# Moving the steady groups' rank matmuls on TensorE, and the first placement step on VectorE, to the next quarter of the slot

A Trainium2 kernel in raw Bass, reviewed for correctness before it was run.

## The reference

~~~python
import numpy as np
import jax
import jax.numpy as jnp
def _softmax(x, axis=-1):
    return jax.nn.softmax(x, axis=axis)
def _gelu(x):
    return jax.nn.gelu(x, approximate=True)
def _silu(x):
    return jax.nn.silu(x)
def _sigmoid(x):
    return jax.nn.sigmoid(x)
def _layernorm(x, axis=-1, eps=1e-05):
    m = jnp.mean(x, axis=axis, keepdims=True)
    v = jnp.var(x, axis=axis, keepdims=True)
    return (x - m) / jnp.sqrt(v + eps)
def _scatter_add(tgt, idx, src, axis=0):
    return tgt.at[idx].add(src)
def _segment_sum(src, seg, n):
    return jax.ops.segment_sum(src, seg, n)
kernel_name = 'mk_sandwich_d1_jaxref_r4_72d827'
def setup_inputs(seed: int=0):
    np.random.seed(seed)
    _w = jnp.asarray
    def _L0_attn_setup():
        import jax, jax.numpy as jnp
        import numpy as np
        D_MODEL = 256
        NUM_HEADS = 16
        D_H = D_MODEL // NUM_HEADS
        BATCH, SEQ = (4, 512)
        key = jax.random.key(seed)
        kx, kq, kk, kv, ko = jax.random.split(key, 5)
        sigma = (2.0 / (D_MODEL + D_MODEL)) ** 0.5
        def trunc(k):
            return jax.random.truncated_normal(k, -3.0, 3.0, (D_MODEL, D_MODEL), dtype=jnp.float32) * sigma
        return {'x': jax.random.normal(kx, (BATCH, SEQ, D_MODEL), dtype=jnp.float32), 'Wq': trunc(kq), 'Wk': trunc(kk), 'Wv': trunc(kv), 'Wo': trunc(ko)}
    _L0_attn_in = _L0_attn_setup()
    def _L0_ffn_setup():
        import jax, jax.numpy as jnp
        import numpy as np
        ALPHA = 1.702
        LIMIT = 7.0
        TOP_K = 2
        key = jax.random.key(seed)
        ks = jax.random.split(key, 4)
        B, S, H, E, I = (2, 256, 256, 8, 512)
        return {'hidden_states': jax.random.normal(ks[0], (B, S, H), jnp.float32), 'router_weight': jax.random.normal(ks[1], (E, H), jnp.float32), 'router_bias': jnp.zeros((E,), jnp.float32), 'gate_up_proj': jax.random.normal(ks[2], (E, H, 2 * I), jnp.float32) * 0.02, 'gate_up_bias': jnp.zeros((E, 2 * I), jnp.float32), 'down_proj': jax.random.normal(ks[3], (E, I, H), jnp.float32) * 0.02, 'down_bias': jnp.zeros((E, H), jnp.float32)}
    _L0_ffn_in = _L0_ffn_setup()
    _d = {'L0_attn_x': _L0_attn_in['x'], 'L0_attn_Wq': _L0_attn_in['Wq'], 'L0_attn_Wk': _L0_attn_in['Wk'], 'L0_attn_Wv': _L0_attn_in['Wv'], 'L0_attn_Wo': _L0_attn_in['Wo'], 'L0_ffn_router_weight': _L0_ffn_in['router_weight'], 'L0_ffn_router_bias': _L0_ffn_in['router_bias'], 'L0_ffn_gate_up_proj': _L0_ffn_in['gate_up_proj'], 'L0_ffn_gate_up_bias': _L0_ffn_in['gate_up_bias'], 'L0_ffn_down_proj': _L0_ffn_in['down_proj'], 'L0_ffn_down_bias': _L0_ffn_in['down_bias']}
    _x0 = _d['L0_attn_x']
    _d['L0_attn_x'] = jax.random.normal(jax.random.fold_in(jax.random.key(seed), 1), (8, 1024, 256), dtype=_x0.dtype)
    del _x0
    return _d
def reference(L0_attn_x, L0_attn_Wq, L0_attn_Wk, L0_attn_Wv, L0_attn_Wo, L0_ffn_router_weight, L0_ffn_router_bias, L0_ffn_gate_up_proj, L0_ffn_gate_up_bias, L0_ffn_down_proj, L0_ffn_down_bias):
    def _L0_attn_ref(x, Wq, Wk, Wv, Wo):
        import jax, jax.numpy as jnp
        import numpy as np
        D_MODEL = 256
        NUM_HEADS = 16
        D_H = D_MODEL // NUM_HEADS
        BATCH, SEQ = (4, 512)
        B, S, D = x.shape
        H, Dh = (NUM_HEADS, D_H)
        q = jnp.einsum('oi,bsi->bso', Wq, x)
        k = jnp.einsum('oi,bsi->bso', Wk, x)
        v = jnp.einsum('oi,bsi->bso', Wv, x)
        q = q.reshape(B, S, H, Dh).transpose(0, 2, 1, 3)
        k = k.reshape(B, S, H, Dh).transpose(0, 2, 1, 3)
        v = v.reshape(B, S, H, Dh).transpose(0, 2, 1, 3)
        scale = 1.0 / jnp.sqrt(jnp.asarray(Dh, dtype=x.dtype))
        score = jnp.einsum('bhnd,bhmd->bhnm', q, k) * scale
        causal = jnp.tril(jnp.ones((S, S), dtype=bool))
        score = jnp.where(causal, score, -jnp.inf)
        attn = jax.nn.softmax(score, axis=-1)
        out = jnp.einsum('bhnm,bhmd->bhnd', attn, v)
        out = out.transpose(0, 2, 1, 3).reshape(B, S, D)
        return jnp.einsum('oi,bsi->bso', Wo, out)
    def _L0_ffn_ref(hidden_states, router_weight, router_bias, gate_up_proj, gate_up_bias, down_proj, down_bias):
        import jax, jax.numpy as jnp
        import numpy as np
        ALPHA = 1.702
        LIMIT = 7.0
        TOP_K = 2
        B, S, H = hidden_states.shape
        E, _, two_I = gate_up_proj.shape
        I = two_I // 2
        flat = hidden_states.reshape(B * S, H)
        logits = flat @ router_weight.T + router_bias
        scores = jax.nn.softmax(logits, axis=-1)
        topk_w, topk_idx = jax.lax.top_k(scores, TOP_K)
        gu = jnp.einsum('th,ehn->ten', flat, gate_up_proj) + gate_up_bias
        gate = jnp.minimum(gu[..., :I], LIMIT)
        up = jnp.clip(gu[..., I:], -LIMIT, LIMIT)
        glu = gate * jax.nn.sigmoid(gate * ALPHA)
        act = (up + 1.0) * glu
        down = jnp.einsum('tei,eih->teh', act, down_proj) + down_bias
        gathered = jnp.take_along_axis(down, topk_idx[:, :, None], axis=1)
        out = (gathered * topk_w[:, :, None]).sum(axis=1)
        return out.reshape(B, S, H)
    x = L0_attn_x
    x = x + _layernorm(_L0_attn_ref(_layernorm(x, axis=-1), L0_attn_Wq, L0_attn_Wk, L0_attn_Wv, L0_attn_Wo), axis=-1)
    x = x + _layernorm(_L0_ffn_ref(_layernorm(x, axis=-1), L0_ffn_router_weight, L0_ffn_router_bias, L0_ffn_gate_up_proj, L0_ffn_gate_up_bias, L0_ffn_down_proj, L0_ffn_down_bias), axis=-1)
    return x
_drawn_inputs = setup_inputs
def setup_inputs(seed=0):
    import zlib
    import numpy as np
    out = dict(_drawn_inputs(seed))
    spreads = {'L0_ffn_router_bias': (0.0, 0.486),
     'L0_ffn_gate_up_bias': (0.0, 0.1),
     'L0_ffn_down_bias': (0.0, 0.1)}
    factors = {}
    for name, (base, spread) in spreads.items():
        noise = np.random.default_rng([zlib.crc32(name.encode()), seed]).standard_normal(out[name].shape)
        drawn = base * np.exp(spread * noise) if base else spread * noise
        out[name] = jnp.asarray(drawn.astype(out[name].dtype))
    for name, factor in factors.items():
        out[name] = (out[name] * factor).astype(out[name].dtype)
    return out
~~~

## The kernel before

This version passed the check below.

Parts that the change does not touch are left out, as marked.

~~~python
from contextlib import ExitStack
import concourse.bass as bass
from concourse import mybir
ALU = mybir.AluOpType
ACT = mybir.ActivationFunctionType
AX = mybir.AxisListType
F32 = mybir.dt.float32
BF16 = mybir.dt.bfloat16
I32 = mybir.dt.int32
U32 = mybir.dt.uint32
P = 128
QUAD = 32
B, S, D = 8, 1024, 256
T = B * S
H, DH = 16, 16
KT = D // P
HALF = 512
NB = HALF // P
SB = S // P
PARTS = 3
E, I = 8, 512
TOPK = 2
KI = I // P
EPS = 1e-5
SCALE = DH ** -0.5
ALPHA, LIMIT = 1.702, 7.0
MASKED = -1.0e30
ROWS = 6 * DH
ROWS_M = ROWS + 2
ROW = D + 5
REGION = T + P
TILES = T * TOPK // P + E - 1
DUMMY = E * REGION
SPARE = 14
ENTRIES = TILES + 6
RX, WX = 4, 4
BESIDE = 47
ENDING = 4
# ... lines 39 to 48 left out
def combine_stage(sem, acc, x1, x1_in, out, free, small):
    STEPS, SHARED = 2 * B, 2 * B - 3
    LOADED = [range(0, 1), range(1, 2)] + [range(n, n + 2) for n in range(2, STEPS, 2)]
# ... lines 52 to 122 left out
def attention_layer(nc, x, wq_t, wk_t, wv_t, wo_t, router_t, router_bias, qk_parts, v_aug, o_t, rden, x1, xs, acc, consts, ident_b, after,
                    constants_in, kept, expert_weights, w_dn_in, biases_in, gate_up, arena, x1_all, x1_in, load_x1, out):
    HEADS, QUADS = B * H, B * H // 4
    SETS, AHEAD = 3, 19
    BEGIN = -AHEAD
    EXPC = [(j, q0 := max(j * P, bank * HALF), (bank + 1) * HALF - q0)
            for bank in range(2) for j in range(SB) if j * P < (bank + 1) * HALF]
    NM = NE = len(EXPC)
    BLOCKS = [(i, k0, min(HALF, (i + 1) * P - k0)) for i in range(SB) for k0 in range(0, (i + 1) * P, HALF)]
    MAXC = []
    for c in range(NM):
        MAXC.append(next(block for block in BLOCKS if block[2] == EXPC[(c + BEGIN + 1) % NE][2] and block not in MAXC))
    FIRST = sum(q0 < HALF for j, q0, w in EXPC)
    RS, RE, RP, RJ = 3, 3, 16, 4
    LOWEST = -3.0e38
    DIAGONAL = [c for c, (j, q0, w) in enumerate(EXPC) if q0 == j * P]
    ND = len(DIAGONAL)
    PAIRS, PER = T // 256, 4
    WIDE = 2 * P
    EARLY = 4
    A_AT = [BEGIN - 22 + 3 * a for a in range(EARLY)] + [BEGIN - 9, BEGIN - 2] + [NE * (a - 6) - 4 for a in range(6, PAIRS)]
    V_AT = [BEGIN - 8 + a for a in range(EARLY)] + [start + 6 for start in A_AT[EARLY:]]
    FIRST_EVEN = 6
    LATE = PAIRS - PER
    C_AT = [NE * (r + 4) + 3 for r in range(LATE)] + [NE * QUADS + d for d in (3, 8, 26, 30)]
    GROUPS = [range(PER * b, PER * b + PER) for b in range(B - 2)] + [range(r, r + 2) for r in range(LATE - PER, PAIRS, 2)]
    G_AT = [C_AT[pairs[-1]] for pairs in GROUPS]
    SCATTERS = [(n, k) for n, pairs in enumerate(GROUPS) for k in range(len(pairs) * 2 * TOPK)]
    STEADY = range(B - 2)
    EVEN = [30 + d for turn in range(0, 4 * NE, NE) for d in (turn, turn + 6, turn + 7, turn + 9, turn + 10)]
    S_AT = [G_AT[n] + (30 + k if n == B - 3 else EVEN[k] if n in STEADY else 27 + (n > B - 2) + k) for n, k in SCATTERS]
    LATE_TABLE_AT = G_AT[-1] + 28
    TABLE_AT, CLEAR_AT = G_AT[B - 3] + 29, max(S_AT) + 4
    TILE_AT = [NE * QUADS + 1 + 2 * n for n in range(BESIDE)]
    SLOTS = range(A_AT[0] - 6, TILE_AT[-1] + 2)
    MOMENTS = [(r, k) for slot, k, r in sorted((C_AT[r] + 3 + (7 if r < LATE else 6) * k, k, r) for r in range(PAIRS) for k in range(2))]
    def groups_due(steady, late, slot, slack=0):
        return [n for n, start in enumerate(G_AT) if start + (steady if n in STEADY else late + slack * (n > B - 2)) == slot]
    def rows_due(steady, quick, late, slot):
# ... lines 162 to 164 left out
    LOADS = 12
    NEVER = SLOTS.stop + NE * QUADS
    Q_STORES = 4
# ... lines 168 to 170 left out
    with ExitStack() as ctx:
        def sb(name, shape, dt=F32):
            return ctx.enter_context(nc.sbuf_tensor(name, shape, dt))
        def sem(name):
            return ctx.enter_context(nc.semaphore(name))
# ... lines 176 to 248 left out
        REST = ENTRIES - BESIDE
# ... lines 250 to 266 left out
        weight = sb("weight", [P, RX])
        place = sb("place", [P, TILES + RX], I32)
        place_now = sb("place_now", [P, 2], I32)
        ps_s = ctx.enter_context(nc.psum_tensor("ps_s", [P, RS, HALF], F32))
        ps_e = ctx.enter_context(nc.psum_tensor("ps_e", [P, RE, HALF], F32))
        ps_o = ctx.enter_context(nc.psum_tensor("ps_o", [P, HALF], F32))
        ps_w = ctx.enter_context(nc.psum_tensor("ps_w", [P, HALF], F32))
# ... lines 274 to 531 left out
        def _(pool):
# ... lines 533 to 544 left out
            def add(n, u, others, own=None):
# ... lines 546 to 549 left out
                pool.wait_ge(placed, n + 1)
                pool.tensor_tensor(place_now[:, u:u + 1], place[:, bass.ds(n, 1)], consts["zero"].bitcast(I32), ALU.add).then_inc(place_ready, 1)
                pool.wait_ge(place_ready, n + 1)
                if own is not None:
# ... lines 554 to 651 left out
        def _(dve):
# ... lines 653 to 689 left out
            def choose(n, q):
# ... lines 691 to 708 left out
                elif q == 2:
                    dve.wait_ge(g_hot, n + 1)
                    dve.tensor_tensor(sels[tiles][:, 0:tiles], hot[:, 0:tiles, 0], hot[:, 0:tiles, 1], ALU.add).then_inc(g_sel, 1)
            def place(n, q):
                half, first, tiles = ring_of(n)
                rows = slice(first, first + tiles)
# ... lines 715 to 735 left out
                elif q == 3:
                    dve.tensor_copy(mine[:, :, D + 2:D + 4], at_f[:, 0:tiles])
                    dve.tensor_scalar(mine[:, :, D + 4], consts["place"][:, first:first + tiles], float(b * S), None, ALU.add)
                    dve.wait_ge(g_rtotal, n + 1)
                    dve.tensor_tensor(mine[:, :, D:D + 2], ex[:, 0:tiles, 0:TOPK],
# ... lines 741 to 808 left out
                    numbers(0, BESIDE)
            def late_table(q):
                if q == 0:
                    dve.wait_ge(g_base, len(GROUPS))
                    dve.tensor_copy(zero_at[:], base).then_inc(zero_at_ready, 1)
                    mark.on(dve.tensor_tensor(count[:], base, consts["region"], ALU.subtract))
                    mark.on(dve.tensor_tensor(shift_n[:], done[:, 1:E + 1], done[:, 0:E], ALU.subtract))
                    mark.on(dve.tensor_scalar(first_at[:], done[:, 0:1], float(P), None, ALU.mult))
                elif q == 1:
                    mark.wait(dve)
                    mark.on(dve.tensor_tensor(above[:], count[:].unsqueeze(2).broadcast_to([P, E, T // P]),
                                              consts["tile_at"][:, 0:T // P].unsqueeze(1).broadcast_to([P, E, T // P]), ALU.is_gt))
                elif q == 2:
                    mark.wait(dve)
                    mark.on(dve.reduce_sum(n_tiles[:], above[:], AX.X))
                elif q == 3:
                    mark.wait(dve)
                    mark.on(dve.tensor_tensor(n_tiles[:], n_tiles[:], done[:, 0:E], ALU.subtract))
                    mark.wait(dve)
                    mark.on(dve.tensor_tensor(upto[:], n_tiles[:].unsqueeze(1).broadcast_to([P, E, E]),
                                              consts["not_after"].rearrange("p (e f) -> p e f", f=E), ALU.mult))
                    mark.on(dve.tensor_tensor(shift_n[:], shift_n[:], n_tiles[:], ALU.subtract))
                elif q == 4:
                    mark.wait(dve)
                    mark.on(dve.reduce_sum(ends[:], upto[:], AX.X))
                    mark.on(dve.tensor_scalar(step[:], shift_n[:], float(P), float(REGION), ALU.mult, ALU.add))
                elif q == 5:
                    mark.wait(dve)
                    dve.wait_ge(pv_done, QUADS * NE)
                    mark.on(dve.tensor_tensor(past, ends[:].unsqueeze(1).broadcast_to([P, REST, E]),
                                              consts["tile"][:, 0:REST].unsqueeze(2).broadcast_to([P, REST, E]), ALU.is_le))
                elif q == 6:
                    mark.wait(dve)
                    mark.on(dve.tensor_tensor(moved, past, step[:].unsqueeze(1).broadcast_to([P, REST, E]), ALU.mult))
                elif q == 7:
                    mark.wait(dve)
                    mark.on(dve.reduce_sum(entry[:, 1, BESIDE:], past, AX.X))
                elif q == 8:
                    mark.on(dve.reduce_sum(entry[:, 0, BESIDE:], moved, AX.X))
                elif q == 9:
                    mark.wait(dve)
                    mark.on(dve.scalar_tensor_tensor(table[:, 0, BESIDE:], entry[:, 0, BESIDE:], first_at[:], consts["tile_at"][:, 0:REST], ALU.add, ALU.add))
                elif q == 10:
                    numbers(BESIDE, ENTRIES)
            def numbers(first, end):
                rest_of, before = slice(first + 1, end), slice(first, end - 1)
                mark.on(dve.tensor_scalar(minus_e[:, first:end], entry[:, 1, first:end], float(E - 1), -1.0, ALU.min, ALU.mult))
                mark.on(dve.tensor_scalar(table[:, 1, first:end], entry[:, 1, first:end], float(E - 1), None, ALU.min))
                mark.on(dve.tensor_copy(table[:, 2, first:first + 1], consts["landed"][:, first:first + 1]))
                mark.on(dve.tensor_tensor(same[:, 0, rest_of], entry[:, 1, rest_of], entry[:, 1, before], ALU.is_equal))
                mark.wait(dve)
                mark.on(dve.scalar_tensor_tensor(same[:, 1, rest_of], entry[:, 1, rest_of], E - 0.5, same[:, 0, rest_of], ALU.is_lt, ALU.mult))
                mark.wait(dve)
                mark.on(dve.scalar_tensor_tensor(table[:, 2, rest_of], same[:, 1, rest_of], -16.0, consts["landed"][:, rest_of], ALU.mult, ALU.add))
                mark.wait(dve)
                dve.sem_inc(tables, 1)
            for g in SLOTS:
                for a in due((BEGIN - 18, BEGIN - 16, BEGIN - 14, BEGIN - 12), 0, g):
                    dve.memset(vout_of(a + 2), 1.0).then_inc(v_ones, 1)
                for s in range(4):
                    m = (g - BEGIN) * 4 + s
                    if 0 <= m < HEADS * NM:
                        maximum(m)
                    n, c = divmod(g - BEGIN, NM)
                    if c == 0 and s == 0 and 1 <= n <= QUADS:
                        both_halves(n - 1)
                    if c == 1 and s == 0 and 1 <= n <= QUADS:
                        max_rows(n - 1)
                    if s == 0:
                        for r in rows_due(-6, -6, -15, g):
                            u = r % 2
                            dve.wait_ge(den_in[u], (r // 2 + 1) * 16)
                            dve.reciprocal(den[:, u], den[:, u]).then_inc(c_den, 1)
                        for r in rows_due(NEVER, -2, -4, g):
                            u = r % 2
                            dve.wait_ge(o_loads[u], (r // 2 + 1) * KT * 16)
                            dve.wait_ge(rd_loads[u], (r // 2 + 1) * KT * 16)
                            dve.wait_ge(c_on, r)
                            dve.tensor_tensor(o_in[:, u], o_in[:, u], rd_in[:, u], ALU.mult).then_inc(c_on, 1)
                        for r in rows_due(NEVER, 7, 7, g):
                            u = r % 2
                            dve.wait_ge(c_yn, r + 1)
                            dve.wait_ge(cx_in[u], (r // 2 + 1) * 16)
                            dve.wait_ge(x1_out[u], r // 2 * 16)
                            dve.wait_ge(c_hn, r - 1)
                            dve.wait_ge(c_x1, r)
                            dve.tensor_tensor(x1_sb[:, u], y[:, u], cx[:, u], ALU.add).then_inc(c_x1, 1)
                        for n in groups_due(19, 20, g):
                            choose(n, 0)
                    if s == 1:
                        for n in groups_due(22, 21, g):
                            choose(n, 1)
                        for n in groups_due(27, NEVER, g):
                            place(n, 0)
                        for a in pairs_due(-6, -16, g):
                            x_there(dve, a)
                            if a >= 1:
                                dve.wait_ge(a_agg, a)
                            for t in range(2):
                                last = dve.bn_stats(a_stats[:, t], x_of(a)[:, t])
                            last.then_inc(a_st, 1)
                        for r in due(C_AT, 3, g):
                            dve.wait_ge(c_raw, r + 1)
                            if r >= 1:
                                dve.wait_ge(c_agg, MOMENTS.index((r - 1, 0)) + 1)
                            for t in range(2):
                                last = dve.bn_stats(c_stats[:, 0, t], y[:, r % 2, t])
                            last.then_inc(c_st, 1)
                        for r in rows_due(10, 9, 9, g):
                            dve.wait_ge(c_x1, r + 1)
                            if r >= 1:
                                dve.wait_ge(c_agg, MOMENTS.index((r - 1, 1)) + 1)
                            for t in range(2):
                                last = dve.bn_stats(c_stats[:, 1, t], x1_sb[:, r % 2, t])
                            last.then_inc(c_st, 1)
                        for r in rows_due(17, 18, 18, g):
                            half, t = r // PER % 2, r % PER * 2
                            dve.wait_ge(c_lg, r + 1)
                            for c in range(t, t + 2):
                                last = dve.max(top[:, half, c], logits[:, half, c])
                            last.then_inc(c_top, 1)
                        for r in rows_due(18, 19, 19, g):
                            half, t = r // PER % 2, r % PER * 2
                            dve.wait_ge(c_top, r + 1)
                            for c in range(t, t + 2):
                                last = dve.max_index(top_at[:, half, c], top[:, half, c], logits[:, half, c])
                            last.then_inc(c_ix, 1)
                    if s == 2:
                        for a in due(A_AT, 4, g):
                            remainder(a, 1)
                        for n in groups_due(25, 22, g):
                            choose(n, 2)
                        for n in groups_due(27, 24, g, 1):
                            place(n, 1)
                        for n in groups_due(28, 25, g, 1):
                            place(n, 2)
                        for n in groups_due(29, 26, g, 1):
                            place(n, 3)
                    if s == 3:
                        for n in groups_due(NEVER, 23, g, 1):
                            place(n, 0)
                        for a in due(A_AT, 2, g):
                            remainder(a, 0)
                        for a in pairs_due(-5, -15, g):
                            u = a % 2
                            dve.wait_ge(a_st, a + 1)
                            if a >= 2:
                                dve.wait_ge(a_shifted, a - 1)
                            for t in range(2):
                                last = dve.bn_aggr(a_mv[:, u, t], a_stats[:, t])
                            last.then_inc(a_agg, 1)
                        for k, offsets in enumerate(((4, 3, 3), (10, 9, 9))):
                            for r in rows_due(*offsets, g):
                                u, n = r % 2, MOMENTS.index((r, k))
                                dve.wait_ge(c_st, n + 1)
                                if r >= 2:
                                    dve.wait_ge(c_shifted, MOMENTS.index((r - 2, k)) + 1)
                                for t in range(2):
                                    last = dve.bn_aggr(c_mv[:, k, u, t], c_stats[:, k, t])
                                last.then_inc(c_agg, 1)
                        for r in rows_due(16, 17, 17, g):
                            half, t = r // PER % 2, r % PER * 2
                            dve.wait_ge(c_r, r + 1)
                            dve.tensor_tensor(logits[:, half, t:t + 2], ps_w[:, 0:2 * E].rearrange("p (c e) -> p c e", e=E),
                                              bias_r[:].unsqueeze(1).broadcast_to([P, 2, E]), ALU.add).then_inc(c_lg, 1)
                early_table(g - TABLE_AT)
                late_table(g - LATE_TABLE_AT)
                if g == NE * (QUADS - 1) + 9:
                    dve.wait_ge(biases_in, 2 * 16)
                    dve.tensor_scalar(b_gu[:, :, KI:2 * KI], b_gu[:, :, KI:2 * KI], 1.0, None, ALU.add).then_inc(one_more, 1)
                if g == NE * QUADS:
                    dve.wait_ge(one_more, 1)
                    dve.wait_ge(tables, 1)
                    e = expert_of(0)
                    gate_rows(0, 0, e)
                    hidden(0, 0, e, first=True)
                for n in due(TILE_AT, 0, g):
                    gate_rows(n + 1, 1 - n % 2, expert_of(n + 1))
                for n in due(TILE_AT, 1, g):
                    hidden(n + 1, 1 - n % 2, expert_of(n + 1))
                    bias_rows(n, n % 2, expert_of(n))
            with dve.Fori(0, (TILES - ENDING - BESIDE) // 2) as i:
                n = i * 2 + BESIDE
                u, middle = BESIDE % 2, expert_of(n + 1)
                gate_rows(n + 1, 1 - u, middle)
                hidden(n + 1, 1 - u, middle)
                bias_rows(n, u, expert_of(n))
                last = expert_of(n + 2)
                gate_rows(n + 2, u, last)
                hidden(n + 2, u, last)
                bias_rows(n + 1, 1 - u, middle)
            for n in range(TILES - ENDING, TILES):
                if n + 1 < TILES:
                    gate_rows(n + 1, 1 - n % 2, expert_of(n + 1))
                    hidden(n + 1, 1 - n % 2, expert_of(n + 1))
                bias_rows(n, n % 2, expert_of(n))
            last_on_vector(dve)
        @block.scalar
        def _(act):
            act.preload_act_table(ACT.Exp)
            act.wait_ge(v_ones, 1)
            def exponential(g, s):
                quad, c = divmod(g, NE)
                j, q0, w = EXPC[c]
                n = g * 4 + s
                if s == 0 and g >= RP // 4:
                    act.wait_ge(pv_done, g - RP // 4 + 1)
                act.wait_ge(e_scores, n + 1)
                act.activation(pw[:, n % RP, 0:w], ps_e[:, n % RE, 0:w], ACT.Exp, scale=SCALE).then_inc(e_done, 1)
            def high(n):
                act.wait_ge(s_rmax, n + 1)
                if n >= 1:
                    act.wait_ge(rows_ps, n)
                act.activation(mpart[:, 0], rmax[:, n % 2].rearrange("p r i -> p (r i)"), ACT.Copy).then_inc(s_mhi, 1)
            def head_out(quad, k):
                act.wait_ge(pv_done, quad * NE + (FIRST if k == 0 else NE))
                if quad >= 1:
                    act.wait_ge(o_out[k], quad * 16)
                act.activation(ot[:, k], ps_o[:], ACT.Copy).then_inc(o_copied, 1)
            def first_part(a, m):
                u, n = a % 2, 2 * a + m
                bank = ps_s[:, m] if a < EARLY else ps_w[:]
                act.wait_ge(a_qk, n + 1)
                if m == 0 and a >= EARLY:
                    act.wait_ge(qk_out[u], a // 2 * Q_STORES * 16)
# ... lines 1034 to 1044 left out
            def settle(n, i, s):
                act.wait_ge(x_in[s], i * 16 + 16)
                act.activation(place[:, bass.ds(n, 1)], xin[:, s, D + 4:D + 5], ACT.Copy).then_inc(placed, 1)
                act.activation(apart[:, s], xin[:, s, D + 2:D + 4], ACT.Abs, bias=minus_e[:, bass.ds(n, 1)]).then_inc(apart_ready, 1)
                act.wait_ge(apart_ready, n + 1)
# ... lines 1050 to 1059 left out
            for g in SLOTS:
# ... lines 1061 to 1064 left out
                for s in range(4):
# ... lines 1066 to 1078 left out
                    if s == 2:
# ... lines 1080 to 1133 left out
                        for r in due(C_AT, 14, g):
# ... lines 1135 to 1137 left out
                            act.activation(h_t[:], ps_w[:].rearrange("p (k t) -> p k t", k=KT), ACT.Copy).then_inc(c_ht, 1)
                        for n in groups_due(20, 21, g):
                            tiles = len(GROUPS[n]) * 2
                            act.wait_ge(g_ex_in, n + 1)
# ... lines 1142 to 1194 left out
        def _(pe):
# ... lines 1196 to 1287 left out
                    elif a >= 2:
                        pe.wait_ge(a_vout, a - 1)
                for k in range(KT):
                    last = by_columns(bank[:, t * D:(t + 1) * D], xn_t_of(a)[:, k, t * P:(t + 1) * P], w_v[:, k],
                                      start=(k == 0), stop=(k == KT - 1))
                if t == 1:
                    last.then_inc(a_v, 1)
            def project(r, t):
                u = r % 2
                if t == 0:
                    bank_free()
                    used.append((c_raw, r + 1))
                if r == 0 and t == 0:
                    pe.wait_ge(c_weights_in, 48)
                if t == 0:
                    pe.wait_ge(c_on, r + 1)
                for k in range(KT):
                    last = by_columns(ps_w[:, t * D:(t + 1) * D], o_in[:, u, k, t * P:(t + 1) * P], w_o[:, k],
                                      start=(k == 0), stop=(k == KT - 1))
                if t == 1:
                    last.then_inc(c_w, 1)
            def turn_rows(r):
                bank_free()
                used.append((c_ht, r + 1))
                pe.wait_ge(c_hn, r + 1)
                b, t0 = r // PER, r % PER * 2
                for k in range(KT):
                    for t in range(2):
                        last = pe.transpose(ps_w[:, k * WIDE + t * P:k * WIDE + (t + 1) * P],
                                            h[:, b % 2, t0 + t, k * P:(k + 1) * P], consts["ident"])
                last.then_inc(c_tps, 1)
            def route(r, t):
                if t == 0:
                    pe.wait_ge(c_ht, r + 1)
                    bank_free()
                    used.append((c_lg, r + 1))
                for k in range(KT):
                    last = by_columns(ps_w[:, t * E:(t + 1) * E], h_t[:, k, t * P:(t + 1) * P], w_r[:, k],
                                      start=(k == 0), stop=(k == KT - 1))
                if t == 1:
                    last.then_inc(c_r, 1)
            def rank(n):
                tiles = len(GROUPS[n]) * 2
                sel = sels[tiles]
                bank_free()
                used.append((g_base, n + 1))
                pe.wait_ge(g_sel, n + 1)
                by_columns(ps_w[:, 0:(tiles + 1) * E], consts["before_b"], sel[:, 0:tiles + 1].rearrange("p c e -> p (c e)"), start=True, stop=False)
                for f in range(tiles):
                    last = by_columns(ps_w[:, (f + 1) * E:(tiles + 1) * E].rearrange("p (c e) -> p c e", e=E), consts["ones_b"],
                                      sel[:, f:f + 1].broadcast_to([P, tiles - f, E]), start=False, stop=(f == tiles - 1))
                last.then_inc(g_k, 1)
            def gate_or_up(n, i, w, u, half, first=False, later=False):
                mine = w_gu[w + 2 if later and w >= 2 else w]
                if not first:
                    pe.wait_ge(up_ready, n - 1)
                pe.wait_ge(xt_ready, n + 1)
                pe.wait_ge(w_in[w], i * 16 + 16)
                for m in range(half * KI, half * KI + KI):
                    for k in range(KT):
                        last = pe.matmul(ps_g[u][half][:, m % KI], mine[:, k, m * P:(m + 1) * P], x_t[:, u, k],
                                         start=(k == 0), stop=(k == KT - 1))
                last.then_inc(gu_ps, 1)
            def turn_tile(n, i, s, to=ps_x, settled=True):
                pe.wait_ge(x_in[s], i * 16 + 16)
                if settled:
                    pe.wait_ge(taken, n + 1)
                for k in range(KT):
                    last = pe.transpose(to[:, k], xin[:, s, k * P:(k + 1) * P], consts["ident"])
                last.then_inc(xt_ps, 1)
            def down_rows(n, u):
                e = pe.value_load(table[0:1, 1, bass.ds(n, 1)], min_val=0, max_val=E - 1)
                pe.wait_ge(act_ready, n + 1)
                for m in range(KI):
                    last = pe.matmul(ps_y[u][:, 0:D], act_h[:, u, m], w_dn[:, bass.ds(e, 1), m], start=(m == 0), stop=(m == KI - 1))
                last.then_inc(y_ps, 1)
            for g in SLOTS:
                if g == BEGIN:
                    pe.wait_ge(a_r1, 2 * EARLY)
                if g == -1:
                    pe.wait_ge(ones, SETS)
                    pe.wait_ge(a_vout, EARLY)
                for s in range(4):
                    m = (g - BEGIN) * 4 + s
                    if 0 <= m < HEADS * NM:
                        max_scores(m)
                    if 0 <= g + 1 < NE * QUADS:
                        exp_scores(g + 1, s)
                    if s == 0:
                        n, c = divmod(g - BEGIN, NM)
                        if c == 1 and 1 <= n <= QUADS:
                            max_rows(n - 1)
                        for n in groups_due(27, NEVER, g):
                            rank(n)
                        for a in due(A_AT, 4, g):
                            q_or_k(a, 1, (2, 3))
                    if s == 1:
                        for a in due(A_AT, 0, g):
                            turn_over(a)
                        for a in due(A_AT, 1, g):
                            q_or_k(a, 0, (0, 1))
                        for a in due(A_AT, 2, g):
                            q_or_k(a, 0, (2, 3))
                        for a in due(V_AT, 0, g):
                            values(a, 1)
                        for a in due(V_AT, -1, g):
                            values(a, 0)
                        for r in due(C_AT, 0, g):
                            project(r, 0)
                        for r in due(C_AT, 1, g):
                            project(r, 1)
                        for r in due(C_AT, 14, g):
                            turn_rows(r)
                        for r in rows_due(16, 17, 17, g):
                            route(r, 0)
                            route(r, 1)
                        for n in groups_due(NEVER, 23, g, 1):
                            rank(n)
                    if s == 2:
                        for a in due(A_AT, 3, g):
                            q_or_k(a, 1, (0, 1))
                        if 0 < g <= NE * QUADS and apart_of(g - 1) == 2:
                            weigh(g - 1, 0, 2)
                if g == NE * (QUADS - 1) + 9:
                    pe.wait_ge(s_cmax, HEADS * NM)
                    pe.wait_ge(rows_sb, QUADS)
                    for n in range(2):
                        turn_tile(n, 0, n, first_x[n], settled=False)
                for half in due((NE * QUADS - 1, NE * QUADS), 0, g):
                    gate_or_up(0, 0, 0, 0, half, first=True)
                if 0 < g <= NE * QUADS:
                    weigh(g - 1, apart_of(g - 1) - 1, apart_of(g - 1))
                for n in due(TILE_AT, 0, g):
                    if n == 0:
                        pe.wait_ge(e_done, NE * QUADS * 4)
                    gate_or_up(n + 1, (n + 1) // WX, (n + 1) % WX, 1 - n % 2, 0, first=(n == 0), later=(n + 1 >= BESIDE))
                    turn_tile(n + 2, (n + 2) // RX, (n + 2) % RX, settled=(n + 2 >= BESIDE))
                for n in due(TILE_AT, 1, g):
                    if n == 0:
                        pe.wait_ge(tables, 1)
                        pe.wait_ge(w_dn_in, E * 16)
                        pe.wait_ge(o_copied, 2 * QUADS)
                    gate_or_up(n + 1, (n + 1) // WX, (n + 1) % WX, 1 - n % 2, 1, first=(n == 0), later=(n + 1 >= BESIDE))
                    down_rows(n, n % 2)
            pe.wait_ge(tables, 2)
            with pe.Fori(0, (TILES - ENDING - BESIDE) // RX) as i:
                for s in range(RX):
                    n, u = i * RX + (BESIDE + s), (BESIDE + s) % 2
                    gate_or_up(n + 1, i + (BESIDE + s + 1) // WX, (BESIDE + s + 1) % WX, 1 - u, 0, later=True)
                    turn_tile(n + 2, i + (BESIDE + s + 2) // RX, (BESIDE + s + 2) % RX)
                    gate_or_up(n + 1, i + (BESIDE + s + 1) // WX, (BESIDE + s + 1) % WX, 1 - u, 1, later=True)
                    down_rows(n, u)
            for n in range(TILES - ENDING, TILES):
                u = n % 2
                if n + 1 < TILES:
                    gate_or_up(n + 1, (n + 1) // WX, (n + 1) % WX, 1 - u, 0, later=True)
                if n + 2 < TILES:
                    turn_tile(n + 2, (n + 2) // RX, (n + 2) % RX)
                if n + 1 < TILES:
                    gate_or_up(n + 1, (n + 1) // WX, (n + 1) % WX, 1 - u, 1, later=True)
                down_rows(n, u)
def ffn_attention_kernel(nc, x, wq_t, wk_t, wv_t, wo_t, router_t, router_bias, gate_up, gate_up_bias, down, down_bias,
                         const32, const16, out):
    def scratch(name, shape, dt=F32):
        return nc.dram_tensor(name, shape, dt, kind="Internal").ap()
    qk_parts = scratch("qk_parts", [B, 2, 2, PARTS, P, S], BF16)
    v_aug = scratch("v_aug", [B, 4, P, SB, 4, 2 * DH])
    o_t = scratch("o_t", [B * H // 4, P, S])
    rden = scratch("rden", [T // 256, H, 256])
    x1 = scratch("x1", [T, D])
    xs = scratch("xs", [DUMMY + SPARE * P, ROW])
    acc = scratch("acc", [T + P, D])
    with ExitStack() as ctx:
        def sb(name, shape, dt=F32):
            return ctx.enter_context(nc.sbuf_tensor(name, shape, dt))
        c32 = sb("c32", list(const32.shape))
        c16 = sb("c16", list(const16.shape), BF16)
        minus_e = sb("minus_e", [P, ENTRIES])
        base = sb("base", [P, E])
        table = sb("table", [P, 3, ENTRIES], I32)
        space = sb("space", [P, E * KI * D + E * D + E * 2 * KI])
        w_dn = space[:, 0:E * KI * D].rearrange("p (e k n) -> p e k n", e=E, k=KI)
        b_dn = space[:, E * KI * D:E * KI * D + E * D].rearrange("p (e d) -> p e d", e=E)
        b_gu = space[:, E * KI * D + E * D:].rearrange("p (e m) -> p e m", e=E)
        arena = sb("arena", [P, 24576])
        consts_in, weights_in, biases_in, x1_in = (ctx.enter_context(nc.semaphore(n)) for n in (
            "consts_in", "expert_weights_in", "expert_biases_in", "x1_in"))
        consts, at = {}, 0
        for name, width in COLUMNS:
            consts[name] = c32[:, at:at + width]
# ... lines 1478 to 1487 left out
COLUMNS = (("ident", P), ("iota_e", E), ("row", 1), ("region", E), ("tile_at", ENTRIES), ("tile", ENTRIES), ("landed", ENTRIES),
           ("not_after", E * E), ("eps", NB), ("power", NB), ("minus", NB), ("place", SB), ("zero", 1))
def constants():
    import numpy as np
    index = np.arange(P)
    wide = {
        "ident": np.eye(P), "iota_e": np.arange(E), "row": index.reshape(P, 1), "region": np.arange(E) * REGION,
        "tile_at": np.arange(ENTRIES) * P, "tile": np.arange(ENTRIES), "landed": (np.arange(ENTRIES) + 1) // 2 * 16,
        "not_after": (np.arange(E)[None, :] <= np.arange(E)[:, None]).reshape(-1),
        "place": index[:, None] + P * np.arange(SB)[None, :] + P, "zero": np.zeros(1),
        "eps": np.full(NB, EPS), "power": np.full(NB, -0.5), "minus": np.full(NB, -1.0),
    }
# ... lines 1500 to 1505 left out
def kernel(L0_attn_x, L0_attn_Wq, L0_attn_Wk, L0_attn_Wv, L0_attn_Wo, L0_ffn_router_weight, L0_ffn_router_bias,
# ... lines 1507 to 1523 left out
    for name, a in arrays.items():
        given["in_" + name] = np.ascontiguousarray(a)
        args.append(nc.dram_tensor("in_" + name, given["in_" + name].shape, mybir.dt.from_np(given["in_" + name].dtype),
                                   kind="ExternalInput").ap())
    args.append(nc.dram_tensor("out_x", (B, S, D), F32, kind="ExternalOutput").ap())
# ... lines 1529 to 1531 left out
~~~

## The change

For steady routing groups, the counting matmuls of `rank(n)` used to follow `max_rows` directly in quarter `s == 0`, and both were competing for the work bank `ps_w`. The change issues `rank(n)` in quarter `s == 1`, so TensorE does another round of `max_scores` and `exp_scores` while the earlier bank contents are drained. The reader `place(n, 0)` on VectorE moves from `s == 1` to `s == 2`, directly ahead of `place(n, 1)`, so that VectorE does not arrive before the ranks are ready. The arithmetic and the semaphore counts stay as they were.

~~~diff
--- before.py
+++ after.py
@@ -897,10 +897,8 @@
                             choose(n, 0)
                     if s == 1:
                         for n in groups_due(22, 21, g):
                             choose(n, 1)
-                        for n in groups_due(27, NEVER, g):
-                            place(n, 0)
                         for a in pairs_due(-6, -16, g):
                             x_there(dve, a)
                             if a >= 1:
                                 dve.wait_ge(a_agg, a)
@@ -937,8 +935,10 @@
                         for a in due(A_AT, 4, g):
                             remainder(a, 1)
                         for n in groups_due(25, 22, g):
                             choose(n, 2)
+                        for n in groups_due(27, NEVER, g):
+                            place(n, 0)
                         for n in groups_due(27, 24, g, 1):
                             place(n, 1)
                         for n in groups_due(28, 25, g, 1):
                             place(n, 2)
@@ -1376,13 +1376,13 @@
                     if s == 0:
                         n, c = divmod(g - BEGIN, NM)
                         if c == 1 and 1 <= n <= QUADS:
                             max_rows(n - 1)
-                        for n in groups_due(27, NEVER, g):
-                            rank(n)
                         for a in due(A_AT, 4, g):
                             q_or_k(a, 1, (2, 3))
                     if s == 1:
+                        for n in groups_due(27, NEVER, g):
+                            rank(n)
                         for a in due(A_AT, 0, g):
                             turn_over(a)
                         for a in due(A_AT, 1, g):
                             q_or_k(a, 0, (0, 1))
~~~

## The check

The check is the build for the chip, then a run in the instruction-level simulator with its race detector on. The run must end, and the outputs must be finite and agree with the reference within bounds. The ways it can end:

A. it passes
B. a data race: two accesses to the same memory (SBUF, PSUM or DRAM) that nothing orders, a PSUM bank conflict among them
C. a semaphore race: a wait that different increments can meet, or an increment or clear that is not ordered with a wait and can change what the wait sees
D. deadlock or hang: instructions wait on each other for ever, whether the build finds the cycle, the simulator stops, or the run times out
E. NaN or inf turns up in an output or on the way
F. wrong values: finite, but they differ from the reference by more than the check allows
G. a read of memory that was never written or still holds another tile's data, or an access out of bounds
H. the build refuses the kernel: no space, an operand or instruction that the hardware rules do not allow, or a check of the builder such as low-precision accumulation
I. the chip stops the program with an error

## The review, before the run

**Which slots are touched.** `EXPC` has 4 + 8 entries, so `NE = NM = 12`, and `BEGIN = -19`. For steady groups `G_AT[n] = 87 + 48n` with n = 0..5. `groups_due(27, NEVER, g)` therefore fires at g = 114, 162, 210, 258, 306 and 354, all congruent to 6 mod 12. Late groups keep their own calls at offset 23 (plus slack): slots 374, 399, 416 and 438.

**Order of users of `ps_w` on TensorE (highest risk).** The bank has one owner at a time, tracked by `bank_free()` and `used.append(...)`. A moved call could land between two halves of another user. The residues mod 12 are:
- `turn_over` is at 8. `q_or_k` is at 9, 10, 11 and 0, because `A_AT = 12(a-6) - 4`.
- `values` is at 1 and 2.
- `project` is at 3 and 4, `turn_rows` at 5, and `route` at 7 (offset 16 for steady rows).

Residue 6 holds none of these. The irregular entries are `A_AT` below zero and late `C_AT` from 387, both outside 114..354. `q_or_k(a, 1, (2, 3))`, which `rank` now follows in the text, never shares its slot.

`max_rows` does share it: (114 + 19) mod 12 = 1, so it runs at `s == 0` of the same slot. It came before `rank` and still does. If it uses `ps_w`, the order of entries in `used` is unchanged. The order of bank users is therefore identical.

**`ps_w`, written by `rank` and read by `place(n, 0)`.** The write is released by `last.then_inc(g_k, 1)`. The next writer is `route` in slot 7, `s == 1`, whose `bank_free()` waits on `(g_base, n + 1)`. `place(n, 0)` in slot 6, `s == 2` still comes before that. The PSUM page of the Trainium skill makes two engines in one bank and quadrant an error; the semaphore pair still separates them. The accumulation inside `rank` (`start=True` once, then `start=False`) is not interrupted, since all its matmuls are issued in one call.

**Deadlock.**
- `rank` now also follows `max_scores` and `exp_scores(g + 1, 1)`. With `RS = RE = 3`, the first should need the maximum three steps back, and the second `exponential(g, 2)`. Neither should need `place(n, 0)`.
- `rank` itself waits on `g_sel`, from `choose(n, 2)` two slots earlier (offset 25).
- On VectorE, `place(n, 0)` now follows `maximum` of quarter 2, whose scores TensorE issues after `rank`. `rank` does not need `place`, and TensorE next needs `g_base` only in slot 7. No cycle.
- The `bn_stats` for `due(C_AT, 3, g)` also falls on residue 6 and now precedes `place(n, 0)`. It waits on `c_raw` for a projection from slots 3 and 4, already issued.
- An unseen ScalarE instruction between exponentials 1 and 2 of that slot that waited on `g_base` would close a cycle; nothing visible suggests one.

**Back-to-back `place(n, 0)` and `place(n, 1)`.** This deserves the least trust. A `maximum` used to stand between them, and the body of q = 1 is not shown. The VectorE page says program order alone does not make a same-engine read-after-write safe. The visible steps always wait explicitly (`dve.wait_ge(g_hot, n + 1)`, `dve.wait_ge(g_rtotal, n + 1)`, `mark.wait(dve)`), and the old `maximum` gave no evident acknowledgement of `place(n, 0)`. A missing wait should already have been a fault before. The text order q = 0, 1, 2, 3 is kept.

**Later readers.** `place(n, 2)` and `place(n, 3)` are at offsets 28 and 29, and steady scatters start at offset 30. `early_table` starts at slot 356, after the last `place(5, 0)` at 354.

**Counts.** Each call still happens once per group, so `g_k` and `g_base` keep their totals. `sels` is rewritten 48 slots later.

**Shapes, numerics, space.** No operand, dtype or allocation changes.

Chances: A 0.89, B 0.03, C 0.01, D 0.03, E 0.01, F 0.01, G 0.01, H 0.01, I 0.00.

Forecast: A

## The result

The version passed the check.

## An earlier try

An earlier version of this change read memory that it had not written, or went out of bounds:

~~~text
RuntimeError: Attempt to read data for sbuf tensor pos (id: 55) accessed memory that's uninitialized
~~~

From that version to this one:

~~~diff
--- before.py
+++ after.py
@@ -930,26 +930,28 @@
                             dve.wait_ge(c_top, r + 1)
                             for c in range(t, t + 2):
                                 last = dve.max_index(top_at[:, half, c], top[:, half, c], logits[:, half, c])
                             last.then_inc(c_ix, 1)
                     if s == 2:
                         for a in due(A_AT, 4, g):
                             remainder(a, 1)
                         for n in groups_due(25, 22, g):
                             choose(n, 2)
+                        for n in groups_due(27, NEVER, g):
+                            place(n, 0)
                         for n in groups_due(27, 24, g, 1):
                             place(n, 1)
                         for n in groups_due(28, 25, g, 1):
                             place(n, 2)
                         for n in groups_due(29, 26, g, 1):
                             place(n, 3)
                     if s == 3:
-                        for n in groups_due(27, 23, g, 1):
+                        for n in groups_due(NEVER, 23, g, 1):
                             place(n, 0)
                         for a in due(A_AT, 2, g):
                             remainder(a, 0)
                         for a in pairs_due(-5, -15, g):
                             u = a % 2
                             dve.wait_ge(a_st, a + 1)
                             if a >= 2:
                                 dve.wait_ge(a_shifted, a - 1)
                             for t in range(2):
@@ -1372,18 +1374,20 @@
                     if 0 <= g + 1 < NE * QUADS:
                         exp_scores(g + 1, s)
                     if s == 0:
                         n, c = divmod(g - BEGIN, NM)
                         if c == 1 and 1 <= n <= QUADS:
                             max_rows(n - 1)
                         for a in due(A_AT, 4, g):
                             q_or_k(a, 1, (2, 3))
                     if s == 1:
+                        for n in groups_due(27, NEVER, g):
+                            rank(n)
                         for a in due(A_AT, 0, g):
                             turn_over(a)
                         for a in due(A_AT, 1, g):
                             q_or_k(a, 0, (0, 1))
                         for a in due(A_AT, 2, g):
                             q_or_k(a, 0, (2, 3))
                         for a in due(V_AT, 0, g):
                             values(a, 1)
                         for a in due(V_AT, -1, g):
@@ -1394,20 +1398,18 @@
                             project(r, 1)
                         for r in due(C_AT, 14, g):
                             turn_rows(r)
                         for r in rows_due(16, 17, 17, g):
                             route(r, 0)
                             route(r, 1)
                         for n in groups_due(NEVER, 23, g, 1):
                             rank(n)
                     if s == 2:
-                        for n in groups_due(27, NEVER, g):
-                            rank(n)
                         for a in due(A_AT, 3, g):
                             q_or_k(a, 1, (0, 1))
                         if 0 < g <= NE * QUADS and apart_of(g - 1) == 2:
                             weigh(g - 1, 0, 2)
                 if g == NE * (QUADS - 1) + 9:
                     pe.wait_ge(s_cmax, HEADS * NM)
                     pe.wait_ge(rows_sb, QUADS)
                     for n in range(2):
                         turn_tile(n, 0, n, first_x[n], settled=False)
~~~

## Which parts matter

Each of these was run through the same check:

- the change without its part at lines 901 to 902 (from `for n in groups_due(27, NEVER, g):`) of the kernel before: failed with a data race ("RaceCondition: Single-core race (core 0) / READ(base) without proper synchronization with prior op WRITE(base) which is DVE instruction #1105, but this READ is only synchronized with DVE instructions through #1104. / Prior Instruction I-8659 : DVE TensorTensor wait:S[g_pos]>=1 out=[dt.float32@base_set:[[8, 128], [1, 8]]] in=[dt.float32@base_set:[[8, 128], [1, 8]], dt.float32@ps_w_set+64:[[512, 128], [1, 8]]] op=AluOpType.add  update:S[g_base]++1")
- the change without its part at lines 941 to 941 (from `for n in groups_due(27, 24, g, 1):`) of the kernel before: read memory that it had not written, or went out of bounds ("RuntimeError: Attempt to read data for sbuf tensor pos (id: 55) accessed memory that's uninitialized")
- the change without its part at lines 1380 to 1381 (from `for n in groups_due(27, NEVER, g):`) of the kernel before: deadlocked ("DeadlockException: Deadlock detected! / simulate(): machine quiescent with 20 timeline(s) still parked — deadlock: /   core 0 I-20167: parked on SemWait { wait: SyncWait { sync_type: semaphore, id: 120, ant_name: Some("e_scores"), wait_mode: sem_ge_imm, wait_value: Some(463), wait_reg: None }, receive_overhead_ns: 8 }")

## Why

The change keeps one `rank` and one `place(n, 0)` per steady group, and it keeps their order against every other printed user of the same data. The steady slots are `G_AT[n] + 27`: 114, 162, 210, 258, 306 and 354.

**`place(n, 0)` before `place(n, 1)`.** By the two runs below, the step q = 0 writes `pos` and q = 1 reads it; both bodies are left out. Both now run in quarter `s == 2` of the same slot, in the text order 0, 1. Two runs pin this:
- The earlier try called `place(n, 0)` for steady groups in `s == 3`, behind `place(n, 1)` of the same slot. It stopped on an uninitialised read of `pos`.
- The change without its addition in `s == 2` never calls `place(n, 0)` for a steady group. It stopped with the same message.

One quarter too late has the same effect on the first group as no call at all. In both runs the read of `pos` was reached rather than parked, so it is not held by a semaphore that only `place(n, 0)` raises. The race message of the run with the old `place` kept shows a wait that can order the pair: the update of `base` waits on `g_pos`, and a following read counts as synchronised with DVE through the instruction before that update. That this update ends q = 0 and that the write of `pos` raises `g_pos` is inferred. The pass under the race detector says the back-to-back pair is ordered.

**`base`.** With the old call kept, `place(n, 0)` runs twice per group, in `s == 1` and in `s == 2`. The printed writer adds `ps_w` totals into `base`, waits on `g_pos` and increments `g_base`. A following read of `base` was synchronised only through the instruction before that write. Which read it was is not printed, but the doubled call is the only difference. Called once per group, each update is ordered before the next.

**`ps_w` on TensorE.** `rank(n)` calls `bank_free()`, appends `(g_base, n + 1)` and waits on `g_sel`. In its slot the only likely other user among the printed calls is `max_rows`, still ahead of it in `s == 0`. The next user is `route` in `s == 1` of the next slot.

For group 0, `route` sits in slot 115, `s == 1`, and `place(0, 0)` in slot 114, `s == 2`. That `place` stands behind the `maximum` of its quarter, whose scores TensorE issues in slot 114, `s == 2`, before `route`. So `route` can wait for `g_base` without a cycle.

**The deadlock run fixes the limit.** With the old `rank` kept, TensorE's order in slot 114 is:
1. first `rank(0)` in `s == 0`;
2. `max_scores` and `exp_scores(115, 1)` in `s == 1`;
3. second `rank(0)` in `s == 1`;
4. `max_scores` and `exp_scores(115, 2)` in `s == 2`.

The parked wait is `e_scores` at 463. From `n + 1` with `n = g * 4 + s`, that is `exponential(115, 2)`, so step 4 was never completed. The second `rank` finds `(g_base, 1)` as the last owner's release. Only `place(0, 0)` gives that, and on VectorE it stands behind the `maximum` of `s == 2`, which needs the `max_scores` of step 4. TensorE waits for VectorE's `place`, and VectorE waits for a later TensorE instruction. The bodies of `bank_free`, `max_scores` and `maximum` are left out, so this reading is inferred, but 463 places the stop after `exp_scores(115, 1)` and no later than `exp_scores(115, 2)`, which fits it.

With a single `rank`, nothing visible between it and step 4 waits on `g_base`.

**Not settled.** The runs with a part left out double or drop a call; none moves only one engine's part. Whether `rank` in `s == 1` with a single `place(n, 0)` left in `s == 1` would pass was not run. Nor was any timing shown.

## On a chip

The Trainium skill's VectorE page says program order alone does not make a same-engine read-after-write safe, so the now adjacent `place(n, 0)` and `place(n, 1)` need a wait for `pos`. The race message shows one, `wait:S[g_pos]>=1` on the update of `base`; that it stands between the write and the read of `pos` is inferred, since the bodies are left out. The simulator pass leaves open whether the move gains any time, on which nothing is shown.

## The review in hindsight

The forecast was right. Two steps decided it. One was the table of slots mod 12, which showed that no other visible user of `ps_w` falls on residue 6 and that `max_rows` stays ahead of `rank`. The other was "The text order q = 0, 1, 2, 3 is kept", the very order the earlier try broke.

The deadlock argument also rested on the right condition: TensorE must not wait on this group's `g_base` before it issues the scores of quarter 2. The run with a doubled `rank` stopped in a way that fits that cycle.

One step was weaker than it reads. "A missing wait should already have been a fault before" assumes that what formerly stood between the two `place` steps, the `maximum` among it, ordered nothing, and the body of `maximum` is not printed. The pass, with the `g_pos` wait in the race message, answers that point for the simulator; the argument alone did not.

## What to carry to other kernels

When a producer and its consumer move inside a slotted schedule, write out each engine's order within the slot, including the later steps that read the result; a consumer one quarter late can be behind its own reader. Check that each call is removed and added exactly once, since here a dropped call gave an unwritten read and a doubled call gave a race or a deadlock. For a bank with one owner at a time, find which engine releases it and what that release stands behind, then confirm that no wait on the release comes before the instruction it depends on.
